# A change to a kernel

A Trainium2 kernel in Tile. Each change is traced through the code before it is run; then its result is given, and at the end why.

## The inputs

From the reference program:

~~~python
kernel_name = 'mk_cond_seq_d1_seqx_r2_4bd396'
~~~

The reference program's inputs, by name, type and shape:

~~~text
x: float32 [8, 1024, 512]
cond_1024: float32 [8, 512]
L0_cond_Wqkv: float32 [512, 1536]
L0_cond_Wproj: float32 [512, 512]
L0_cond_bproj: float32 [512]
L0_cond_W1: float32 [512, 2048]
L0_cond_b1: float32 [2048]
L0_cond_W2: float32 [2048, 512]
L0_cond_b2: float32 [512]
L0_cond_g1: float32 [512]
L0_cond_be1: float32 [512]
L0_cond_g2: float32 [512]
L0_cond_be2: float32 [512]
L0_cond_Wada: float32 [512, 3072]
L0_cond_bada: float32 [3072]
~~~

## The kernel

This version passes the check below. Parts that the changes do not touch are left out, as marked.

~~~python
from contextlib import ExitStack
import concourse.bass as bass
import concourse.tile as tile
from concourse import mybir
from concourse.bass import ts
from concourse.masks import make_causal_mask, make_identity
from concourse._compat import with_exitstack
F32 = mybir.dt.float32
BF16 = mybir.dt.bfloat16
AF = mybir.ActivationFunctionType
ALU = mybir.AluOpType
AX = mybir.AxisListType
PSUM = bass.MemoryType.PSUM
H = 16
EPS = 1e-5
MASKED = -1e30
@with_exitstack
def kernel_body(
    ctx: ExitStack,
    tc: tile.TileContext,
    x: bass.AP,
    cond: bass.AP,
# ... lines 23 to 36 left out
):
    nc = tc.nc
    B, T, D = x.shape
    HD = W1.shape[1]
    P = 128
    hd = D // H
    scale = float(hd) ** -0.5
    TB = 512
    NTT = TB // P
    NHALF = T // TB
    NC = D // P
    NF = HD // P
    HPG = P // hd
    NMOD = 6 * NC
    NQ = HD // D
    HB = D // 2
    RING = 8
    const = ctx.enter_context(tc.tile_pool(name="const", bufs=1))
    wp = ctx.enter_context(tc.tile_pool(name="wp", bufs=RING))
    kvp = ctx.enter_context(tc.tile_pool(name="kvp", bufs=3))
    act = ctx.enter_context(tc.tile_pool(name="act", bufs=2))
    xrp = ctx.enter_context(tc.tile_pool(name="xrp", bufs=2))
    pp = ctx.enter_context(tc.tile_pool(name="pp", bufs=1))
    rowp = ctx.enter_context(tc.tile_pool(name="rowp", bufs=1))
    tmp = ctx.enter_context(tc.tile_pool(name="tmp", bufs=2))
    small = ctx.enter_context(tc.tile_pool(name="small", bufs=2))
    kept = ctx.enter_context(tc.tile_pool(name="kept", bufs=1, space=bass.MemoryType.DRAM))
    ps_st = ctx.enter_context(tc.tile_pool(name="ps_st", bufs=1, space=PSUM))
    ps_po = ctx.enter_context(tc.tile_pool(name="ps_po", bufs=1, space=PSUM))
    ps_l = ctx.enter_context(tc.tile_pool(name="ps_l", bufs=1, space=PSUM))
    ctx.enter_context(tc.manual_schedule())
    blocks = [(b, h) for b in range(B) for h in range(NHALF)]
    NB = len(blocks)
    now = {"PE": 0.0, "DVE": 0.0, "ACT": 0.0, "POOL": 0.0, "SP": 0.0, "DMA": 0.0}
    written, left = {}, {}
    shape = [None]
    pool_spans = []
    NEVER = float("inf")
    SYNC, PIPE, SWITCH, TABLE = 100, 250, 150, 1283
    COLUMN = 0.84
    ISSUE, BEGIN, LAND = 425, 1000, 1200
    table = [None]
    spent = [0.0]
    def due(reads=(), writes=()):
        t = 0.0
        for k in reads:
            t = max(t, written.get(k, 0.0))
        for k in writes:
            t = max(t, left.get(k, 0.0))
        return t
    def note(engine, ns, reads=(), writes=(), port=False):
        start = max(now[engine], due(reads, writes))
        if port:
            start = max([start] + [b for a, b in pool_spans if a <= start < b])
        end = start + ns
        now[engine] = end
        if engine == "POOL":
            pool_spans.append((start, end))
            del pool_spans[:-16]
        for k in reads:
            left[k] = max(left.get(k, 0.0), end + SYNC)
        for k in writes:
            written[k] = end + SYNC
        return end
    def note_dma(ns, reads=(), writes=(), after=0.0):
        begun = max(now["SP"], due(reads, ()), after)
        now["SP"] = begun + ISSUE
        now["DMA"] = max(begun + BEGIN, now["DMA"]) + ns
        for k in writes:
            written[k] = now["DMA"] + LAND
    def note_pe(ns, form, reads=(), writes=()):
        now["PE"] = max(now["PE"], due(reads, writes))
        if shape[0] != form:
            shape[0] = form
            now["PE"] += SWITCH
        note("PE", ns, reads)
        spent[0] += ns
        for k in writes:
            written[k] = now["PE"] + PIPE
    def note_act(ns, func, reads=(), writes=()):
        if func is not None and table[0] != func:
            table[0] = func
            ns += TABLE
        note("ACT", ns, reads, writes)
    def sooner(reads, writes, dve, act):
        t = due(reads, writes)
        return "DVE" if max(now["DVE"], t) + dve <= max(now["ACT"], t) + act else "ACT"
    margin = [1500]
    def either(out, a, b, op, reads, writes):
        n = 1
        for d in out.shape[1:]:
            n *= d
        on_dve, on_pool = 60 + 1.24 * n, 120 + 2.28 * n
        t = due(reads, writes)
        if max(now["DVE"], t) + on_dve + margin[0] < max(now["POOL"], t) + on_pool:
            nc.vector.tensor_tensor(out, a, b, op)
            note("DVE", on_dve, reads, writes, port=True)
        else:
            nc.gpsimd.tensor_tensor(out, a, b, op)
            note("POOL", on_pool, reads, writes)
    banks = [ps_l.tile([P, TB], F32, tag=f"l{i}", name=f"bank_{i}") for i in range(3)]
    live = [False] * len(banks)
    BANK = "a bank"
    def bank_at():
        free = [left.get(("l", i), 0.0) for i in range(3) if not live[i]]
        return min(free, default=NEVER)
    def lin_bank():
        i = min(
            (i for i in range(3) if not live[i]),
            key=lambda i: left.get(("l", i), 0.0),
        )
        live[i] = True
        return i
    def copy_out(dst, bank, src, writes=(), last=True):
        key = ("l", bank)
        if sooner([key], writes, 690, 585) == "DVE":
            nc.vector.tensor_copy(dst, src)
            note("DVE", 690, [key], writes)
        else:
            nc.scalar.copy(dst, src)
            note_act(585, None, [key], writes)
        live[bank] = not last
    def combine_out(out, bank, src, other, reads=(), writes=(), op=ALU.add, last=True):
        ready = due([("l", bank)], writes)
        if op is ALU.add and out is not other and max(now["DVE"], ready) > max(now["ACT"], ready) + 3500:
            nc.scalar.copy(out, src)
            note_act(585, None, [("l", bank)], writes)
            either(out, out, other, op, [*reads, *writes], writes)
        else:
            nc.vector.tensor_tensor(out, src, other, op)
            note("DVE", 690, [("l", bank), *reads], writes)
        live[bank] = not last
    def matmul(ps, lhsT, rhs, start, stop, reads=(), bank=None):
        for j in range(HPG):
            r = slice(j * hd, (j + 1) * hd)
            columns = lhsT[:, r] if len(lhsT.shape) == 2 else lhsT[:, j, :]
            nc.tensor.matmul(
                ps[r, :], columns, rhs, start=start, stop=stop, skip_group_check=True
            )
        n = 1
        for d in rhs.shape[1:]:
            n *= d
        note_pe(2 * COLUMN * n, "columns", reads, [] if bank is None else [("l", bank)])
    MM = 853
    TR = 108
    def rows_of(w, i, k):
        r0 = (i * NC + k) * P
        return w[r0 : r0 + P, :]
    def quarter(w, i, kh, fh):
        r0, f0 = kh * HB, i * D + fh * HB
        if w is W2:
            r0, f0 = kh * (HD // 2) + i * HB, fh * HB
        return w[r0 : r0 + HB, f0 : f0 + HB].rearrange("(k p) n -> p k n", p=P)
    def mlp_steps(n):
        return [("u", n, i) for i in range(NQ)] + [("d", n, part) for part in range(4)]
# ... lines 192 to 198 left out
    late = []
    for w in range(1, NB):
        n = w - 1
        m = mlp_steps(n)
        even = blocks[n][1] == 0
        rows_a = [("rows", blocks[n][0], "a")] if even else []
        rows_m = [("rows", blocks[n][0], "m")] if even else []
        own = m[:1] + ([("load_xa", w + 2)] if w + 2 < NB else []) + m[1:3]
        own += [("norm_a", w + 2)] if w + 2 < NB else []
        if w == NB - 1:
            steps = late[:2] + rows_a + [("proj", n), ("mt", n)] + late[2:]
            steps += rows_m + own + m[3:5] + [("load_xr", w)]
            late = m[5:]
        else:
            steps = late + [("v", w)] + rows_a + [("proj", n), ("mt", n), ("k", w + 1)]
            if w > 3 and blocks[w][1]:
                steps = late[:-1] + rows_a + [("proj", n), ("mt", n)] + late[-1:] + [("k", w + 1)]
            if w == 2:
                steps = late + [("v", w), ("k", w + 1)] + rows_a + [("proj", n), ("mt", n)]
            if w == 1:
                steps = rows_a + [("k", w + 1), ("proj", n), ("mt", n)]
            early_v = [("v", w + 1)] if w > 2 and not blocks[w][1] else []
            steps += early_v + [("q", w + 1)] + rows_m + own
            at = [("at", w + 2)] if w + 2 < NB else []
            if blocks[w][1] == 0:
                steps += m[3:5] + [("load_xr", w)]
                late = m[5:6] + at + m[6:]
            else:
                steps += m[3:5] + [("load_xr", w)] + m[5:6] + at
                late = m[6:]
        plan[w] = steps
    n = NB - 1
    plan[NB] = late[:-1] + [("beside", late[-1]), ("proj", n), ("mt", n)] + mlp_steps(n)
    kept_sums = {}
    column_source = {"k": (Wqkv, 1), "q": (Wqkv, 0), "v": (Wqkv, 2)}
    def by_quarters(n):
        return 0 < n < NB - 1 and (blocks[n][1])
    def source_of(step):
        kind = step[0]
        if kind == "u":
            return W1, step[-1]
        if kind == "proj":
            return Wproj, 0
        return column_source[kind]
    ORDER = ("A11", "A12", "S2", "S1", "S3", "S4", "A22")
    DOWN_ORDER = (("A11", "S1"), ("S4", "A12"), ("S2",), ("S3", "A22"))
    AT = {"A11": (0, 0), "A12": (1, 0), "A22": (1, 1)}
    FULL = {"A11": (0, 0), "A12": (1, 0), "A21": (0, 1), "A22": (1, 1)}
    RAW = ((0, 0), (1, 0), (0, 1), (1, 1))
    GATES = {"a": (2, bproj), "m": (5, b2)}
    def raw_step(step):
        return step[0] in ("k", "q", "v") and step[1] == 0
    def pieces_of(step):
        kind = step[0]
        if kind == "mod":
            return [(Wada, step[1], kh, fh) for kh, fh in RAW]
        if kind == "gates":
            return [(Wada, GATES[step[1]][0], kh, fh) for kh, fh in RAW]
        if kind == "beside":
            return pieces_of(step[1])
        if kind == "proj" and not by_quarters(step[1]):
            return [(Wproj, 0, k) for k in range(NC)]
        if kind == "d":
            return [
                (W2, i, *AT[a]) if a in AT else (W2, i, a)
                for a in DOWN_ORDER[step[2]]
                for i in range(NQ)
            ]
        if kind == "sums":
            return [(*source_of(step[1:]), kh, fh) for kh, fh in RAW]
# ... lines 269 to 273 left out
        return []
    order = [at for w in range(-1, NB + 1) for step in plan[w] for at in pieces_of(step)]
    costs = {"at": 16 * TR, "mt": 16 * TR, "gates": 4 * MM, "mod": 32 * TR}
    costs.update({kind: 14 * MM for kind in ("k", "q", "v", "u", "proj")})
    def planned_time(w):
        parts = sum(8 * MM * len(DOWN_ORDER[step[2]]) for step in plan[w] if step[0] == "d")
        return parts + sum(costs.get(step[0], 0) for step in plan[w])
    ring, used, taken = [], set(), [0]
    freed = {}
    def fetch():
        while len(ring) < len(order) and (len(ring) < RING or len(ring) - RING in used):
# ... lines 285 to 289 left out
            w = wp.tile([P, D], F32, tag="w", name=f"w_{i}")
# ... lines 291 to 298 left out
    def take(count):
        i = taken[0]
        taken[0] += count
        return list(range(i, taken[0]))
    def piece(i):
        fetch()
        assert len(ring) > i
        return ring[i]
    def release(*indices):
        used.update(indices)
        for i in indices:
            freed.setdefault(i, now["PE"])
        fetch()
    def halves(i):
        return piece(i).rearrange("p (k n) -> p k n", n=HB)
    cond_sb = tmp.tile([P, TB], F32, tag="y", name="cond_sb")[:B, :]
# ... lines 315 to 317 left out
    rows = tmp.tile([P, TB], F32, tag="y", name="rows")[:n_rows, :P]
    at, r0 = [], 0
# ... lines 320 to 323 left out
    O_G1, O_BE1, O_G2, O_BE2, O_BPROJ, O_B2, O_B1, O_BADA = at
    by_pe = {"a0", "a1", "m0", "m1", f"m{NB - 2}", f"m{NB - 1}"}
    Q = P // NTT
    def hat_tile(key):
        return tmp.tile([P, NTT, D], F32, tag="hat", name=f"hat_{key}", bufs=1)
    def load_x(n):
        b, h = blocks[n]
        rows = hat_tile(f"a{n}")
        written["hat free"] = NEVER
        for t in range(NTT):
            some = x[b, h * TB + t * P : h * TB + (t + 1) * P, :]
            if f"a{n}" in by_pe:
                nc.sync.dma_start(rows[:, t, :], some)
            else:
                nc.sync.dma_start(rows[ts(t, Q), :, :], some.rearrange("(t i) d -> i t d", i=Q))
            note_dma(3600, [], [("x", f"a{n}")])
        return rows
    x_pre = {0: load_x(0)}
    fetch()
    ident = const.tile([P, P], F32, tag="ident", name="ident")
    make_identity(nc, ident)
    mask = const.tile([P, P], F32, tag="mask", name="mask")
    make_causal_mask(nc, mask, MASKED)
    eps = const.tile([P, 1], F32, tag="eps", name="eps")
    nc.gpsimd.memset(eps, EPS)
    ones = const.tile([P, hd], F32, tag="ones", name="ones")
    nc.gpsimd.memset(ones, 1.0)
    minus_half = const.tile([P, NTT], F32, tag="minus_half", name="minus_half")
    nc.gpsimd.memset(minus_half, -0.5)
    minus_ones = const.tile([P, P], BF16, tag="minus_ones", name="minus_ones")
    nc.gpsimd.memset(minus_ones, -1.0)
    mcols = const.tile([P, NTT, P], BF16, tag="mcols", name="mcols")
    nc.gpsimd.memset(mcols, 0.0)
    ident_b = const.tile([P, P], BF16, tag="ident_b", name="ident_b")
    nc.vector.tensor_copy(ident_b, ident)
    cond_act = tmp.tile([P, TB], F32, tag="top", name="cond_act", bufs=1)[:B, :]
    nc.scalar.activation(cond_act, cond_sb, AF.Silu)
    warm = const.tile([P, 1], F32, tag="warm", name="warm")
# ... lines 362 to 366 left out
    condT = const.tile([P, NC, B], F32, tag="condT", name="condT")
# ... lines 368 to 370 left out
    cols = const.tile([P, n_rows], F32, tag="cols", name="cols")
    nc.vector.tensor_copy(cols, pcols)
    modT = const.tile([P, NMOD, B], F32, tag="modT", name="modT")
    def modulation(i):
        at = take(4)
# ... lines 376 to 395 left out
    def half(i, size):
        return slice(i * size, (i + 1) * size)
    def spread(o):
        return cols[:, o : o + NC].unsqueeze(2).to_broadcast([P, NC, B])
    def norm_columns(name, shift_at, gain_at, o_g, o_b):
        gain = const.tile([P, NC, B], F32, tag=f"gain{name}", name=f"gain{name}")
        shift = const.tile([P, NC, B], F32, tag=f"shift{name}", name=f"shift{name}")
        one_plus = small.tile([P, NC, B], F32, tag="onep", name=f"onep{name}")
        nc.vector.tensor_scalar(one_plus, modT[:, ts(gain_at, NC), :], 1.0, None, ALU.add)
        nc.vector.tensor_tensor(gain, one_plus, spread(o_g), ALU.mult)
        nc.vector.tensor_tensor(shift, one_plus, spread(o_b), ALU.mult)
        nc.vector.tensor_tensor(shift, shift, modT[:, ts(shift_at, NC), :], ALU.add)
        return gain, shift
# ... lines 409 to 411 left out
    def gates(kind):
        i, bias = GATES[kind]
        at = take(4)
# ... lines 415 to 418 left out
        b_gate = tmp.tile([P, D], F32, tag="y", name=f"b_gate_{kind}")[:B, :]
        b_out = tmp.tile([P, D], F32, tag="y", name=f"b_out_{kind}")[:B, :]
# ... lines 421 to 427 left out
        for fh in range(2):
            for k in range(NC):
# ... lines 430 to 434 left out
                )
                note_pe(2 * COLUMN * HB, "columns", [], [("l", bank)])
        release(*at)
        combine_out(b_gate, bank, ps, b_gate)
        nc.vector.tensor_tensor(b_out, b_out, b_gate, ALU.mult)
        note("DVE", 700, [], [("gate", kind)], port=True)
        for name, row in ((f"g{kind}", b_gate), (f"gb{kind}", b_out)):
            kept_rows[name] = kept.tile([B, D], F32, tag=f"kept_{name}", name=f"kept_{name}")
            nc.sync.dma_start(kept_rows[name], row)
            note_dma(200, [("gate", kind)])
    def gate_broadcasts(b, kind):
        name = f"g{kind}"
        row = rowp.tile([P, D], F32, tag=f"row{name}", name=f"row_{name}_{b}")
        nc.sync.dma_start(row, kept_rows[name][b : b + 1, :].to_broadcast([P, D]))
        gate_rows[name] = row
        note_dma(900, [], [("row", name)])
    def bias_row(n, kind):
        b = blocks[n][0]
        row = rowp.tile([P, D], F32, tag="rowgb", name=f"row_gb{kind}_{n}")
        nc.sync.dma_start(row, kept_rows[f"gb{kind}"][b : b + 1, :].to_broadcast([P, D]))
        gate_rows[f"gb{kind}"] = row
        note_dma(900, ["rowgb free"], [("row", f"gb{kind}", n)])
    jobs = []
    def add_job(job, reads, first=False):
        at = sum(1 for other in jobs if other[2]) if first else len(jobs)
        jobs.insert(at, (job, reads, first))
    def run_jobs(everything=False):
        while jobs and (
            everything or (now["DVE"] <= now["PE"] and due(jobs[0][1]) <= now["PE"])
        ):
            jobs.pop(0)[0]()
    act_jobs = []
    def run_act_jobs(everything=False):
        while act_jobs and (
            everything or (min(now["ACT"], now["DVE"]) <= now["PE"] + 1500 and due(act_jobs[0][1]) <= now["PE"])
        ):
            act_jobs.pop(0)[0]()
    pool_jobs = []
    def run_pool_jobs(everything=False):
        while pool_jobs and (
            everything or (now["POOL"] <= now["PE"] and due(pool_jobs[0][1]) <= now["PE"])
        ):
            pool_jobs.pop(0)[0]()
    excursions = []
    alone = [True]
    def excursion(job, reads, first=False):
        if alone[0]:
            job()
        else:
            excursions.insert(0 if first else len(excursions), (job, reads))
    def run_excursions(limit=None):
        n = len(excursions) if limit is None else min(limit, len(excursions))
        for _ in range(n):
            excursions.pop(0)[0]()
    def hurry():
        while jobs and due(jobs[0][1]) <= now["PE"] + 500:
            jobs.pop(0)[0]()
        while act_jobs and due(act_jobs[0][1]) <= now["PE"] + 500:
            act_jobs.pop(0)[0]()
        while excursions and due(excursions[0][1]) <= now["PE"] + 500:
            excursions.pop(0)[0]()
    hats = {}
    def normalize(tiles, key, sources):
# ... lines 498 to 500 left out
        mv = small.tile([P, NTT, 2], F32, tag="mv", name=f"mv_{key}")
        rstd = small.tile([P, NTT], F32, tag="rstd", name=f"rstd_{key}")
        offset = small.tile([P, NTT], F32, tag="offset", name=f"offset_{key}")
        def statistics(t):
            st = small.tile([P, nc.vector.BN_STATS_DIM], F32, tag="st", name=f"st_{key}_{t}")
# ... lines 506 to 518 left out
        def root():
            nc.scalar.activation(rstd, mv[:, :, 1], AF.Sqrt, bias=eps)
            note_act(300, "sqrt", [("mv", key)], [("rstd", key)])
            nc.vector.reciprocal(rstd, rstd)
            nc.vector.scalar_tensor_tensor(offset, mv[:, :, 0], -1.0, rstd, ALU.mult, ALU.mult)
            note("DVE", 360, [("rstd", key)], [("rstd", key)], port=True)
        def power():
            nc.gpsimd.tensor_scalar(rstd, mv[:, :, 1], EPS, None, ALU.add)
            nc.gpsimd.tensor_tensor(rstd, rstd, minus_half, ALU.pow)
            nc.gpsimd.tensor_scalar(offset, mv[:, :, 0], -1.0, None, ALU.mult)
            nc.gpsimd.tensor_tensor(offset, offset, rstd, ALU.mult)
            note("POOL", 1500, [("mv", key)], [("rstd", key)])
# ... lines 531 to 548 left out
    def normalize_tile(xt, key, t, source):
        mv = small.tile([P, 2], F32, tag="mv1", name=f"mv_{key}_{t}")
        rstd = small.tile([P, 1], F32, tag="rstd1", name=f"rstd_{key}_{t}")
        offset = small.tile([P, 1], F32, tag="offset1", name=f"offset_{key}_{t}")
        st = small.tile([P, nc.vector.BN_STATS_DIM], F32, tag="st", name=f"st_{key}_{t}")
# ... lines 554 to 559 left out
        def apply():
            nc.vector.reciprocal(rstd, rstd)
            nc.vector.scalar_tensor_tensor(offset, mv[:, 0:1], -1.0, rstd, ALU.mult, ALU.mult)
            note("DVE", 360, [("rstd", key, t)], [("rstd", key, t)], port=True)
            if t == 0:
                hats[key] = hat_tile(key)
            nc.scalar.activation(hats[key][:, t, :], xt, AF.Identity, bias=offset, scale=rstd)
            note_act(800, None, [("rstd", key, t)], [("hat", key, t)])
        return apply
    def turn(key, rows, xm):
        small_blocks = xm.rearrange("p c n -> p (c n)")
        by_tile = small_blocks.rearrange("p (m h t i) -> p h m t i", m=NTT, h=NC, t=NTT)
        written["blocks", key] = NEVER
        def turn_tile(t):
            into = by_tile[:, :, :, t, :]
            nc.vector.transpose(into, rows[:, t, :].rearrange("p (h m i) -> p h m i", m=NTT, i=Q))
            done = [("blocks", key)] if t == NTT - 1 else []
            note("DVE", 620, [("hat", key, t)], done)
        for t in range(NTT):
            add_job(lambda t=t: turn_tile(t), [("hat", key, t)], key[0] == "m")
        yield [("blocks", key)], []
        held = kept.tile([P, NTT * D], F32, tag=f"held_{turns[0] % 2}", name=f"held_{key}")
        turns[0] += 1
        nc.sync.dma_start(held, small_blocks)
        note_dma(2600, [("blocks", key)], [("held", key)])
        yield [("held", key)], []
        for m in range(NTT):
            some = held[:, ts(m, D)].rearrange("(a i) d -> i a d", i=Q)
            nc.sync.dma_start(rows[ts(m, Q), :, :], some)
            note_dma(1250, [("held", key)], [("turned", key)])
        yield [("turned", key)], []
    HOLDING = 8000
    turns = [0]
    def modulated(key, gain, shift, b, guards):
        for t in ("B11", "B21", "B22", "T1", "T2", "T3", "T4"):
            written[key, t] = NEVER
        turned = key not in by_pe
        if turned:
            yield [*(("hat", key, t) for t in range(NTT)), *guards], []
        else:
            yield [("hat", key, 0), *guards], [BANK]
        got = hats.pop(key)
        if key in m_tiles:
            xm, sums = m_tiles.pop(key)
        else:
            xm = act.tile([P, NC, TB], F32, tag="xm", name=f"xm_{key}")
            sums = act.tile([P, 3, 2, HB], F32, tag="t", name=f"t_{key}")
        one, two = slice(0, 2), slice(2, 4)
        left_half, right_half = slice(0, HB), slice(HB, TB)
        part = {
            "B11": xm[:, one, left_half],
            "B21": xm[:, two, left_half],
            "B22": xm[:, two, right_half],
            "T1": xm[:, one, right_half],
            "T2": sums[:, 0, :, :],
            "T3": sums[:, 1, :, :],
            "T4": sums[:, 2, :, :],
        }
        xm_of[key] = part
        at = {t: (key, t) for t in part}
        if turned:
            yield from turn(key, got, xm)
        for c in range(NC):
            if turned:
                if c:
                    yield [("turned", key)], []
                source, out = ("turned", key), xm[:, c, :].rearrange("p (a x) -> p a x", x=P)
                values = got[:, :, ts(c, P)]
                if key[0] == "m":
                    out = xm[:, c, :].rearrange("p (t a x) -> p t a x", t=2, a=NTT)
                    values = values.rearrange("p a (t x) -> p t a x", t=2)
            else:
                if c:
                    yield [("hat", key, 0)], [BANK]
                bank = lin_bank()
                source, out, values = ("l", bank), xm[:, c, :], banks[bank]
                for t in range(NTT):
                    if t:
                        yield [("hat", key, t)], []
                    nc.tensor.transpose(banks[bank][:, ts(t, P)], got[:, t, ts(c, P)], ident)
                    note_pe(TR, "whole", [("hat", key, t)], [("l", bank)])
# ... lines 641 to 664 left out
    def accumulate(pairs, reads=(), close=True, uses=(), free=False):
        yield [*reads, *(("w", i) for i in uses[:1])], [BANK]
        bank = lin_bank()
        for i, (lhsT, rhs) in enumerate(pairs):
            if i:
                yield [], []
            landed = [("w", i) for i in uses[i : i + 1]]
            matmul(banks[bank], lhsT, rhs, i == 0, close and i == len(pairs) - 1, [*reads, *landed], bank)
            if free:
                freed[uses[i]] = now["PE"]
        return bank
# ... lines 676 to 678 left out
    SUMS = (("S1", "A21", "A22", ALU.add), ("S2", "S1", "A11", ALU.subtract),
            ("S3", "A11", "A21", ALU.subtract), ("S4", "A12", "S2", ALU.subtract))
    LABEL = {id(Wqkv): "qkv", id(W1): "up", id(W2): "down", id(Wproj): "proj"}
    def keep(w, i, a, piece, reads):
        at = kept.tile([P, D], F32, tag=f"kept_{LABEL[id(w)]}_{i}_{a}", name=f"kept_{LABEL[id(w)]}_{i}_{a}")
        kept_sums[id(w), i, a] = at
        nc.sync.dma_start(at, piece)
        note_dma(680, reads)
    def weight_sums(step, part):
        w, i = source_of(step)
        stage = act.tile([P, NC, TB], F32, tag="hT", name=f"sums_{step[0]}_{i}", bufs=NQ)
        got = {"A11": part[0, 0], "A12": part[1, 0], "A21": part[0, 1], "A22": part[1, 1]}
        for j, (out, a, b, op) in enumerate(SUMS):
            got[out] = stage[:, j, :].rearrange("p (k n) -> p k n", n=HB)
            nc.gpsimd.tensor_tensor(got[out], got[a], got[b], op)
            keys = [("sums", *step, x) for x in (a, b)]
            note("POOL", 1290, keys, [("sums", *step, out)])
            keep(w, i, out, stage[:, j, :], [("sums", *step, out)])
        return got
    IN_PLACE = (("A22", "A21", "A22", ALU.add, "S1"), ("A21", "A11", "A21", ALU.subtract, "S3"),
                ("A11", "A22", "A11", ALU.subtract, "S2"), ("A12", "A12", "A11", ALU.subtract, "S4"))
    def preparation():
        todo = [(W1, i) for i in range(NQ)] + [(W2, i) for i in range(NQ)] + [(Wproj, 0)]
        loaded = []
        def load(w, i):
            stage = act.tile([P, NC, TB], F32, tag="hT", name=f"prep_{LABEL[id(w)]}_{i}", bufs=NQ)
            got = {}
            for j, kf in enumerate(RAW):
                a = next(a for a in ("A11", "A12", "A21", "A22") if FULL[a] == kf)
                got[a] = stage[:, j, :]
                nc.sync.dma_start(got[a].rearrange("p (k n) -> p k n", n=HB), quarter(w, i, *kf))
                note_dma(680, [], [("prep", LABEL[id(w)], i, a)])
            loaded.append((w, i, got, due([("prep", LABEL[id(w)], i, a) for a in got])))
# ... lines 712 to 724 left out
    def run_preparation(everything=False):
        while prepared[0] is not None:
            if not everything and (
                now["PE"] < prepared[0][1] or min(now["POOL"], now["DVE"]) > now["PE"]
            ):
                return
            try:
                prepared[0][1] = next(prepared[0][0])
            except StopIteration:
                prepared[0] = None
                written["prepared"] = 0.0
    summed = {}
    def sum_weights(step):
        at = take(4)
        part = {kf: halves(j) for kf, j in zip(RAW, at)}
        w = weight_sums(step, part)
        w.update({a: part[kf] for a, kf in AT.items()})
        summed[step] = at, w
    tail_key = [None]
    def strassen(step, x, dest, target, row, done, settled=None):
# ... lines 745 to 777 left out
        def blocks_of(bank):
            return banks[bank].rearrange("p (i n) -> p i n", n=HB)
        def partial(kind):
            return tmp.tile([P, 2, HB], F32, tag=kind, name=f"{kind}_{name}", bufs=1)
        def deliver(f, t, bank, other=None, reads=(), last=True):
            if settled is not None:
                settled(f, t, bank, blocks_of(bank), other, reads, last)
            elif other is None:
                copy_out(dest(f, t), bank, blocks_of(bank), [target], last)
            else:
                combine_out(dest(f, t), bank, blocks_of(bank), other, reads, [target], last=last)
# ... lines 789 to 792 left out
        before = tail_key[0]
# ... lines 794 to 800 left out
        u2 = partial("u2")
# ... lines 802 to 807 left out
        combine_out(u4, c, blocks_of(c), u2, [k2], [k4], last=False)
        d = yield from product("S3", "T3")
        deliver(1, 1, d, u4, [k4], False)
        key = ("tail", *step)
        def tail():
            yield from product("S4", "B22", c)
            deliver(0, 1, c, u2, [k2])
            yield from product("A22", "T4", d)
            deliver(1, 0, d, u2, [k2])
            if raw:
                release(*at)
            written[key] = 0.0
            done()
        written[key] = NEVER
        tail_key[0] = key
        start(tail())
    def project_T(step, store, pool, tag, done):
        n = step[1]
        if tag == "kT" and n == 3:
            dst = act.tile([P, NC, TB], F32, tag="hT", name=f"{tag}_early_{n}", bufs=NQ)
            done = lambda: start(move_k(n))
        else:
            dst = pool.tile([P, NC, TB], F32, tag=tag, name=f"{tag}_{n}")
        store[n] = dst
        yield from strassen(
# ... lines 833 to 836 left out
            False,
            done,
        )
    def project_v(step):
# ... lines 841 to 844 left out
        def valued_now():
            valued.add(n)
            written["v done", n] = 0.0
            if early:
                start(move_v(n))
        if early:
            v = act.tile([P, NTT, D], F32, tag="hT", name=f"v_early_{n}", bufs=NQ)
        else:
            v = kvp.tile([P, NTT, D], F32, tag="v", name=f"v_{n}", bufs=2)
# ... lines 854 to 862 left out
    def move_k(n):
        yield [("free for v", n - 1)], []
        k = kvp.tile([P, NC, TB], F32, tag="kT", name=f"kT_{n}")
        nc.sync.dma_start(k, kTs[n])
        written["kT moved", n] = now["PE"] + LANDING
        yield [("kT moved", n)], []
        kTs[n] = k
    def move_v(n):
        yield [("free for v", n)], []
        v = kvp.tile([P, NTT, D], F32, tag="v", name=f"v_{n}", bufs=2)
        nc.sync.dma_start(v, vs[n])
        written["v moved", n] = now["PE"] + LANDING
        yield [("v moved", n)], []
        vs[n] = v
    residual = {}
    y_count, y_keys = [0], {}
    def y_key(kind, new=False):
        if kind not in y_keys or new:
            y_keys[kind] = ("y", y_count[0] % 2)
            y_count[0] += 1
        return y_keys[kind]
    LANDING = 10000
    def add_to(xt, other, reads, writes, op=ALU.add):
        either(xt, xt, other, op, [*reads, *writes], writes)
    m_tiles = {}
    def project_quarters(n):
        key = f"p{n}"
        for t in range(NTT):
            written["hat", f"m{n}", t] = NEVER
        written["row", "gbm", n] = NEVER
        yield [("attended", n), ("xr begun", n)], []
        attT = qTs[n]
        one, two = slice(0, 2), slice(2, 4)
        left_half, right_half = slice(0, HB), slice(HB, TB)
        part = {
            "B11": attT[:, one, left_half],
            "B12": attT[:, one, right_half],
            "B21": attT[:, two, left_half],
            "B22": attT[:, two, right_half],
        }
        xm_of[key] = part
        at = {t: (key, t) for t in ("B11", "B12", "B21", "B22", "T1", "T2", "T3", "T4")}
        for t in part:
            written[at[t]] = written.get(("att", n), 0.0)
        for t in ("T1", "T2", "T3", "T4"):
            written[at[t]] = NEVER
        def sums_of():
            yield [("v done", n + 1)], []
            xm = act.tile([P, NC, TB], F32, tag="xm", name=f"xm_m{n}")
            sums = act.tile([P, 3, 2, HB], F32, tag="t", name=f"t_m{n}")
            m_tiles[f"m{n}"] = xm, sums
            part["T1"] = xm[:, one, left_half]
            part.update({f"T{i + 2}": sums[:, i, :, :] for i in range(3)})
            for out, a, b in (("T1", "B12", "B11"), ("T2", "B22", "T1")):
                nc.vector.tensor_tensor(part[out], part[a], part[b], ALU.subtract)
                note("DVE", 700, [at[a], at[b]], [at[out]], port=True)
            for out, a, b in (("T3", "T2", "B11"), ("T4", "B21", "T2")):
                either(part[out], part[a], part[b], ALU.subtract, [at[a], at[b]], [at[out]])
        start(sums_of())
        def settled(f, t, bank, ps, other, reads, last):
            for _ in range(2):
                if pool_jobs:
                    pool_jobs.pop(0)[0]()
            c = half(f, HB)
            gate = gate_rows["ga"][:, c].unsqueeze(1).to_broadcast([P, 2, HB])
            y = tmp.tile([P, 2, HB], F32, tag="y", name=f"y_{n}_{f}_{t}", bufs=2)
            ky = y_key("proj", True)
            if other is None:
                combine_out(y, bank, ps, gate, [("row", "ga")], [ky], ALU.mult, last=last)
            else:
                combine_out(y, bank, ps, other, reads, [ky], last=last)
                add_to(y, gate, [("row", "ga")], [ky], ALU.mult)
            keys = [("xr", n, 2 * t), ("xr", n, 2 * t + 1)]
            add_to(residual[n][:, half(t, 2), c], y, [ky], keys)
        def next_row():
            yield ["rowgb free"], []
            bias_row(n, "m")
        def done():
            run_pool_jobs(True)
            start(next_row())
            normalize(residual[n], f"m{n}", [("xr", n, t) for t in range(NTT)])
        yield from strassen(("proj", n), key, None, None, True, done, settled)
    def project_out(n):
        if by_quarters(n):
            yield from project_quarters(n)
            return
        at = take(NC)
        yield [("attended", n), ("xr begun", n)], []
        attT = qTs[n]
        tiles = [residual[n][:, t, :] for t in range(NTT)]
        last = n == NB - 1
        begun = []
        def begin(t):
            bank = yield from accumulate(
                [(attT[:, c, ts(t, P)], piece(at[c])) for c in range(NC - 1)], [("att", n)], False
            )
            begun.append(bank)
        for t, xt in enumerate(tiles):
# ... lines 961 to 976 left out
            y = tmp.tile([P, D], F32, tag="y", name=f"y_{n}_{t}", bufs=2)
# ... lines 978 to 993 left out
        def next_row():
            yield ["rowgb free"], []
            bias_row(n, "m")
# ... lines 997 to 1000 left out
    def up(step):
        _, n, q = step
        def gelu():
            for i in range(NC):
                f = q * NC + i
                nc.scalar.activation(
                    hT[:, i, :], hT[:, i, :], AF.Gelu, bias=cols[:, O_B1 + f : O_B1 + f + 1]
                )
                k = q // 2 + 1
                note_act(590, "gelu", [("h", n, q)], [(n, f"B{k}1"), (n, f"B{k}2"), ("g", n, q)])
        def finished():
            if q == NQ - 1:
                written["m used", n] = 0.0
            excursion(gelu, [("h", n, q)], first=True)
        if (n, q) == (0, 0):
            yield ["prepared up"], []
        if (n, q) == (NB - 1, 0):
            yield [("down done", n - 1)], []
        written["g", n, q] = NEVER
        hT = act.tile([P, NC, TB], F32, tag="hT", name=f"hT_{n}_{q}", bufs=NQ)
# ... lines 1021 to 1030 left out
    def settle(n, f, t, y, ky):
        c = half(f, HB)
        gate = gate_rows["gm"][:, c].unsqueeze(1).to_broadcast([P, 2, HB])
        keys = [("xr", n, 2 * t), ("xr", n, 2 * t + 1)]
        add_to(y, gate, [("row", "gm")], [ky], ALU.mult)
        add_to(residual[n][:, half(t, 2), c], y, [ky], keys)
    unstored = {}
    def some_rows(of, n, t):
        b, h = blocks[n]
        rows = of[b, h * TB + 2 * t * P : h * TB + (2 * t + 2) * P, :]
        return rows.rearrange("(t p) d -> p t d", p=P)
    def store(n, t):
        unstored.setdefault(n, 2)
        def when_added():
            yield [("xr", n, 2 * t), ("xr", n, 2 * t + 1)], []
            nc.sync.dma_start(some_rows(out, n, t), residual[n][:, half(t, 2), :])
            note_dma(1500, [("xr", n, 2 * t), ("xr", n, 2 * t + 1)])
            unstored[n] -= 1
            if unstored[n] == 0:
                written["stored", n] = now["PE"]
        start(when_added())
    def load_xr(n):
        if n > 1:
            yield [("stored", n - 2)], []
        xr = xrp.tile([P, NTT, D], F32, tag="xr", name=f"xr_{n}")
# ... lines 1056 to 1063 left out
        def add(t):
            add_to(xr[:, t, :], gate_rows["gba"], [row], [("xr", n, t)])
            if t == NTT - 1:
                written["rowgb free"] = due([("xr", n, i) for i in range(NTT)])
# ... lines 1068 to 1070 left out
    def down(n, part):
        left_half, right_half = slice(0, HB), slice(HB, TB)
        at = iter(take(NQ * len(DOWN_ORDER[part])))
# ... lines 1074 to 1077 left out
        def combine(engine, out, a, b):
            for q in range(2):
                views = [hTs[n, 2 * places[o][0] + q][:, :, places[o][1]] for o in (out, a, b)]
                if engine is nc.vector:
                    engine.tensor_tensor(*views, ALU.subtract)
                    note("DVE", 1250, [(n, a), (n, b)], [(n, out)], port=True)
                else:
                    either(*views, ALU.subtract, [(n, a), (n, b)], [(n, out)])
# ... lines 1086 to 1110 left out
        def last_product(u3, next_pieces):
# ... lines 1112 to 1114 left out
            xr = residual[n]
            b, h = blocks[n]
            for m in range(2):
                nc.vector.tensor_tensor(u3[:, m, :], u3[:, m, :], gate, ALU.mult)
                nc.vector.tensor_tensor(xr[:, m, c], xr[:, m, c], u3[:, m, :], ALU.add)
                note("DVE", 800, [key("u3")], [("xr", n, m)])
            for m in range(2):
# ... lines 1122 to 1133 left out
                y = tmp.tile([P, HB], F32, tag="y", name=f"y_last_{m}")
# ... lines 1135 to 1141 left out
        def stage(kind, tag, bufs=1):
            return tmp.tile([P, 2, HB], F32, tag=tag, name=f"{kind}_d_{n}", bufs=bufs)
        def key(kind):
            return {"u1": "p1", "u3": "p1", "u5": "u4", "u2": "u2"}.get(kind) or y_key(kind)
# ... lines 1146 to 1178 left out
        else:
# ... lines 1180 to 1185 left out
            store(n, 1)
            if n == NB - 1:
                yield from last_product(u3, next_pieces=[next(at) for _ in range(NQ)])
                return
# ... lines 1190 to 1195 left out
            for q in range(NQ):
                hTs.pop((n, q))
            written["down done", n] = 0.0
    def perform(step):
        kind = step[0]
# ... lines 1201 to 1215 left out
        elif kind == "at":
            n = step[1]
            guards = [("m used", n - 3)] if n > 2 else [("v done", 0)] if n == 2 else []
            start(modulated(f"a{n}", *columns_of["a"], blocks[n][0], guards))
        elif kind == "beside":
            start(perform(step[1]))
        elif kind == "sums":
            sum_weights(step[1:])
        elif kind == "mt":
            n = step[1]
            guards = [("v done", n + 1)]
            start(modulated(f"m{n}", *columns_of["m"], blocks[n][0], guards))
        elif kind == "k":
            if step[1] != 3:
# ... lines 1230 to 1246 left out
    def linear(windows):
        for w in windows:
            for step in plan[w]:
                yield from perform(step)
    main, sides = [None, None], []
    stream = {"due": 0.0, "rate": 0.0}
    def advance(thread):
        try:
            thread[1] = next(thread[0])
        except StopIteration:
            thread[0] = None
            if thread is not main:
                sides.remove(thread)
    def start(it):
        thread = [it, None]
        sides.append(thread)
        advance(thread)
    def wait_of(need):
        reads, writes = need
        t = due(reads, [k for k in writes if k is not BANK])
        if BANK in writes:
            t = max(t, bank_at())
        return max(0.0, t - now["PE"])
    def threads():
        return sides + ([main] if main[0] is not None else [])
    def linear_wait():
        return min((wait_of(thread[1]) for thread in threads()), default=NEVER)
# ... lines 1274 to 1282 left out
        before = spent[0]
        advance(min(threads(), key=lambda thread: wait_of(thread[1])))
# ... lines 1285 to 1289 left out
    def drain():
        while threads():
            work()
    done_linear = [0.0]
    def open_main(windows, rate):
        main[0] = linear(windows)
        stream["due"] = done_linear[0] = 0.0
        stream["rate"] = rate
        advance(main)
    def until(condition):
        while not condition():
            work()
# ... lines 1302 to 1318 left out
    TRIANGLE = [[0], [1, 3], [2]]
    groups = [(n, g) for n in range(NB) for g in range(NC)]
    def score_units(n, g):
        h = blocks[n][1]
        whole = [[(qt, kh, 0, TB, g)] for kh in range(h) for qt in range(NTT)]
        for tri in TRIANGLE:
# ... lines 1325 to 1335 left out
    def weight_units(n, g):
        h = blocks[n][1]
        whole = [[(k, 0, TB, g)] for k in range(h * NTT)]
        for tri in TRIANGLE:
# ... lines 1340 to 1358 left out
    def keys_of(n, kh):
        return kTs[n - blocks[n][1] + kh]
    def diagonals(parts, sc):
        if parts[-1][4] == parts[0][4]:
            first, span = parts[0][3] - P, len(parts) * P
            return span, sc[:, :, first : first + span].rearrange("p j (a c) -> p j a c", c=P)
        return 2 * P, sc.rearrange("p j (a c) -> p j a c", c=2 * P)[:, :, :, P:]
    def scores(n, g, parts):
        h = blocks[n][1]
        for gg in {part[4]: None for part in parts}:
            if (n, gg) not in maxima:
                maxima[n, gg] = small.tile([P, 2, NTT, HPG], F32, tag="mx", name=f"mx_{n}_{gg}")
# ... lines 1371 to 1381 left out
    def scores_by_heads(n, g, parts, reads):
        h = blocks[n][1]
        for some in (range(HPG - 1), range(HPG - 1, HPG)):
            step_aside(reads, [BANK])
            of = {j: lin_bank() for j in some}
            for qt, kh, c0, w, gg in parts:
                for j, bank in of.items():
# ... lines 1389 to 1396 left out
                    )
                note_pe(2 * COLUMN * w, "rows", reads, [("l", bank) for bank in of.values()])
            for j, bank in of.items():
                if parts[0][1] == h:
# ... lines 1401 to 1411 left out
    def scores_at_once(n, g, parts, reads):
        h = blocks[n][1]
        step_aside(reads, ["st"])
        sc = ps_st.tile([P, HPG, TB], F32, tag="st", name=f"sc_{n}_{g}_{parts[0][0]}_{parts[0][1]}")
        for qt, kh, c0, w, gg in parts:
            for j in range(HPG):
# ... lines 1418 to 1425 left out
                )
            note_pe(2 * COLUMN * w, "rows", reads, ["st"])
        if parts[0][1] == h:
            span, place = diagonals(parts, sc)
# ... lines 1430 to 1437 left out
    def split_maxima(n, g, h):
# ... lines 1439 to 1442 left out
        rest = small.tile([P, NTT, HPG], F32, tag="rest", name=f"rest_{n}_{g}")
# ... lines 1444 to 1459 left out
    def maxima_rows():
        while rows_due:
# ... lines 1462 to 1464 left out
            for qt in range(NTT):
                for j in range(HPG):
# ... lines 1467 to 1470 left out
                    )
            note_pe(TB * COLUMN / 2, "columns", [("rows", n, g)], [("l", bank)])
            row = tmp.tile([P, TB], BF16, tag="mrow", name=f"mrow_{n}_{g}")
            nc.scalar.copy(row, banks[bank])
# ... lines 1475 to 1480 left out
    def weights_T(n, g, parts):
        h = blocks[n][1]
        qT = qTs[n]
        reads = [("qT", n), ("kT", n)] + [("mrow", n, gg) for gg in {part[3] for part in parts}]
        step_aside(reads, ["st"])
        st = ps_st.tile([P, HPG, TB], F32, tag="st", name=f"st_{n}_{g}_{parts[0][0]}")
# ... lines 1487 to 1498 left out
        for k, c0, w, gg in parts:
            kT = keys_of(n, k // NTT)
            for j in range(HPG):
# ... lines 1502 to 1509 left out
                )
            note_pe(2.5 * COLUMN * w, "rows", reads, ["st"])
        slot = free_p.pop(0)
        pT = pp.tile([P, HPG, TB], F32, tag=f"p{slot}", name=f"pT_{n}_{g}_{parts[0][0]}")
# ... lines 1514 to 1530 left out
    def weigh(n, g, parts, pT, slot, last):
        h = blocks[n][1]
        reads = [("p", slot), ("v", n - h + parts[-1][0] // NTT)]
        step_aside(reads, ["po"] if parts[0][0] == 0 else [])
        if parts[0][0] == 0:
            outs[n, g] = ps_po.tile([P, TB], F32, tag="o", name=f"po_{n}_{g}")
        po = outs[n, g]
        for k, c0, w, _ in parts:
            v = vs[n - h + k // NTT]
            for j in range(HPG):
# ... lines 1541 to 1548 left out
                )
            note_pe(2 * COLUMN * w, "columns", reads, ["po"])
    def finish(n, g):
        run_jobs(True)
        acc, slot = totals.pop((n, g))
# ... lines 1554 to 1557 left out
        for i, (c0, w, term, held) in enumerate(terms):
            for j in range(HPG):
# ... lines 1560 to 1563 left out
                )
            note_pe(2 * COLUMN * w, "columns", [("acc", n, g), ("p", held)], [("l", bank)])
        free_p.extend([slot, *(held for *_, held in more)])
        top = tmp.tile([P, TB], F32, tag="top", name=f"top_{n}_{g}", bufs=1)
        rec = tmp.tile([P, TB], F32, tag="rec", name=f"rec_{n}_{g}", bufs=1)
# ... lines 1569 to 1571 left out
        live[bank] = False
# ... lines 1573 to 1575 left out
        def invert(i):
            some = rec[:, i * part : (i + 1) * part]
            nc.vector.reciprocal(some, some)
            note("DVE", 920, [kr], [kr])
# ... lines 1580 to 1593 left out
        def quotient():
            invert(3)
            if n == NB - 1 and g == NC - 2:
                nc.vector.tensor_tensor(qTs[n][:, g, :], top, rec, ALU.mult)
                note("DVE", 700, [kr, "top"], [("att", n)], port=True)
            else:
                nc.gpsimd.tensor_tensor(qTs[n][:, g, :], top, rec, ALU.mult)
                note("POOL", 1285, [kr, "top"], [("att", n)])
            if g == NC - 1:
                written["attended", n] = 0.0
# ... lines 1604 to 1622 left out
    def attend():
        previous = None
        for n in range(NB):
            h = blocks[n][1]
            slots = []
            mine = sum(exp_need(parts) for g in range(NC) for parts in weight_units(n, g))
# ... lines 1629 to 1674 left out
    def close(n, g, parts, pT, slot, last):
        until(lambda: n - blocks[n][1] + parts[-1][0] // NTT in valued)
        own, other = [[part for part in parts if (part[3] == g) == of] for of in (True, False)]
        weigh(n, g, own, pT, slot, last)
        if other:
            shared[n, g + 1] = other, pT, slot
        elif parts[0][0] > 0 and (n, g) != first_end:
            free_p.append(slot)
        if parts[0][0] == 0:
            totals[n, g] = (pT, slot)
            if (n, g) in shared:
                more, pT, slot = shared.pop((n, g))
                weigh(n, g, more, pT, slot, False)
                add_weights(n, g, more, pT, slot)
                if (n, g) != first_end:
                    free_p.append(slot)
        if last:
            finish(n, g)
    def next_scores():
        until(lambda: units[unit_at[0]][0] in projected)
        scores(*units[unit_at[0]])
        unit_at[0] += 1
    def pace(ns):
        stream["due"] += ns * stream["rate"]
    def exp_need(parts):
        used = parts[-1][1] + parts[-1][2]
        return 600 + 900 * used / TB
    def score_need(n, g, parts):
        ns = 300 + sum(100 + 2100 * w / TB for _, _, _, w, _ in parts)
        return ns + (150 + 550 * len(parts) if parts[0][1] == blocks[n][1] else 0)
    needs = sum(exp_need(parts) for n in range(NB) for g in range(NC) for parts in weight_units(n, g))
    needs += sum(score_need(*unit) for unit in units)
    for n in range(NB):
        written["attended", n] = NEVER
        written["v done", n] = NEVER
        written["stored", n] = NEVER
        written["down done", n] = NEVER
        written["xr begun", n] = NEVER
        written["m used", n] = NEVER
        if n > 1:
            written["free for v", n] = NEVER
        if n > 2:
            written["free for k", n] = NEVER
    for t in range(NTT):
        written["att", NB - 1, t] = NEVER
    normalize(x_pre.pop(0), "a0", [("x", "a0")] * NTT)
    run_jobs(True)
    open_main([-1], 1.0)
    until(lambda: 0 in projected)
    for _ in range(len(TRIANGLE)):
        next_scores()
    maxima_rows()
    next_scores()
    until(lambda: main[0] is None)
    alone[0] = False
    open_main(range(NB + 1), 1.0)
    open_unit = attend()
    alone[0] = True
    margin[0] = 0
    run_excursions()
    run_jobs(True)
    written["attended", NB - 1] = 0.0
    close(*open_unit)
    run_jobs(True)
    drain()
_INS = [
    "x",
    "cond_1024",
    "L0_cond_Wqkv",
    "L0_cond_Wproj",
    "L0_cond_bproj",
    "L0_cond_W1",
    "L0_cond_b1",
# ... lines 1748 to 1756 left out
_OUTS = [((8, 1024, 512), "float32")]
def kernel(**inputs):
# ... lines 1759 to 1765 left out
    for name in _INS:
        a = _np.ascontiguousarray(inputs[name])
        arrays[f"in_{name}_dram"] = a
        args.append(
            nc.dram_tensor(
# ... lines 1771 to 1773 left out
    for i, (shape, dtype) in enumerate(_OUTS):
        dt = _mybir.dt.from_np(_np.dtype(dtype))
        args.append(nc.dram_tensor(f"out_{i}_dram", shape, dt, kind="ExternalOutput").ap())
# ... lines 1777 to 1782 left out
~~~

## The check

Each version is built for the chip and then run in the instruction-level simulator with its race detector on. The run must end, and the outputs must be finite and agree with the reference within bounds. A version can fail by a data race, a semaphore race, a deadlock, NaN or inf, wrong values, a read of memory that it has not written, or a refusal by the build. The simulator fills memory that was never written with NaN and refuses most reads of bytes that still belong to an earlier tile. Tile gives a tile its slot at its first write; tiles of one tag take their slots in the order in which the code first writes them, while other ready work may be reordered; a deadlock over slots is found when the kernel is built.

## Change 1, to the kernel above

~~~diff
--- before.py
+++ after.py
@@ -72,8 +72,8 @@
     shape = [None]
     pool_spans = []
     NEVER = float("inf")
-    SYNC, PIPE, SWITCH, TABLE = 100, 250, 150, 1283
-    COLUMN = 0.84
+    SYNC, PIPE, SWITCH, TABLE = 100, 250, 151, 1283
+    COLUMN = 0.8408
     ISSUE, BEGIN, LAND = 425, 1000, 1200
     table = [None]
     spent = [0.0]
@@ -232,7 +232,7 @@
     kept_sums = {}
     column_source = {"k": (Wqkv, 1), "q": (Wqkv, 0), "v": (Wqkv, 2)}
     def by_quarters(n):
-        return 0 < n < NB - 1 and (blocks[n][1])
+        return 0 < n < NB - 1
     def source_of(step):
         kind = step[0]
         if kind == "u":
@@ -604,6 +604,8 @@
         else:
             xm = act.tile([P, NC, TB], F32, tag="xm", name=f"xm_{key}")
             sums = act.tile([P, 3, 2, HB], F32, tag="t", name=f"t_{key}")
+        if key[0] == "a":
+            written["placed", int(key[1:])] = 0.0
         one, two = slice(0, 2), slice(2, 4)
         left_half, right_half = slice(0, HB), slice(HB, TB)
         part = {
@@ -907,7 +909,7 @@
         for t in ("T1", "T2", "T3", "T4"):
             written[at[t]] = NEVER
         def sums_of():
-            yield [("v done", n + 1)], []
+            yield [("v done", n + 1), *([("placed", n + 2)] if n + 2 < NB else [])], []
             xm = act.tile([P, NC, TB], F32, tag="xm", name=f"xm_m{n}")
             sums = act.tile([P, 3, 2, HB], F32, tag="t", name=f"t_m{n}")
             m_tiles[f"m{n}"] = xm, sums
@@ -1711,6 +1713,7 @@
         written["down done", n] = NEVER
         written["xr begun", n] = NEVER
         written["m used", n] = NEVER
+        written["placed", n] = NEVER
         if n > 1:
             written["free for v", n] = NEVER
         if n > 2:
~~~

### Trace

1. The hunks, in order.
   - `SWITCH` 150→151 and `COLUMN` 0.84→0.8408: cost-model numbers only. They shift host-side interleaving and touch no tile.
   - `by_quarters(n)`: loses the odd-half condition, so `proj` of even n joins. It touches `pieces_of`, `project_out`, the `wp` ring, and tags `xm`, `t`, `y` and the Strassen partials.
   - `modulated`: for an "a" key, sets `written["placed", n]` once `xm` and `sums` are named.
   - `sums_of`: also waits for `("placed", n + 2)` when n+2 < NB.
   - Setup: `written["placed", n] = NEVER`.

2. Counts: `out` is (8,1024,512), so B=8, T=1024, D=512, NHALF=2, NB=16, NC=4. `by_quarters` was true for 1,3,…,13 and is now true for 1…14. New: 2,4,…,14.

3. Do the weight pieces agree? `order` and `project_out` both call `by_quarters`, so both switch together. `proj` 1 was already Strassen and precedes every new user, so the kept Wproj sums exist by then. Part of `pieces_of` is left out. Nothing wrong shows.

4. Can `placed` be waited for without ever being set? For n=1, `("at", 3)` is in window 1 and `proj` 1 in window 2. For n=2, `("at", 4)` sits in the `late` list of window 2 and starts at the head of window 3, before `proj` 2. For n=4, window 5 runs `late[:-1]` = d1, at 6, d2, before `proj` 4. For n=13, at 15 comes from window 13. For n=14, 16 < 16 is false, so no wait. The at-guard `("m used", n-1)` comes from up steps of window n. `NEVER` is written before `open_main([-1])`, so a0 does not lose its mark. No circular wait here.

5. Slots of `xm` and `t`, two each: at n+2 follows the use of m n-1, and m n follows `("v done", n + 1)`. For even n, v n+1 is either the early v of window n or, at n=2, `("v", 3)` ahead of `proj` 2. Both holders can be released. This closes.

6. Is m14 usable, being in `by_pe`? m1 is also in `by_pe` and already takes `project_quarters` with `normalize`. `m_tiles` is filled, and `modulated` pops it. Gate row `ga` is loaded by `rows_a` just before `proj` of even n. Closed as far as printed.

7. What surrounds an even `proj` in the plan? `mlp_steps` gives u0..u3, d0..d3, so `m[6:]` is d2, d3. For w even, `late = m[5:6] + at + m[6:]`. For w > 3 and odd, `steps = late[:-1] + rows_a + [("proj", n), ("mt", n)] + late[-1:]`. Window 5 therefore runs d1(3), at 6, d2(3), proj(4), mt(4), d3(3). Window 15 uses `late[:2]`, giving d1(13), d2(13), proj(14), then d3(13). Window 3 is exempt: `late` is complete before `proj` 2.

8. Does anything live across d2→d3? `DOWN_ORDER` puts S2 alone in part 2, with S3 and A22 in part 3. Strassen's scheme needs the sum holding S2's product when S3 is added. `down` stages partials through `tmp.tile(..., tag=tag, bufs=bufs)` with bufs=1 by default, and its keys map u1, u3→"p1", u5→"u4", u2→"u2". The calls choosing the tags are left out, but these keys name the same buffers as `strassen`.

9. Does `proj` now claim those tags? `project_quarters` ends in `yield from strassen(...)`, where `u2 = partial("u2")` and `u4` are `tmp` tiles with bufs=1. Formerly an even `proj` used `accumulate` and `y` tiles. Its position between d2 and d3 took no such slot. Each quartered odd `proj` follows the whole of `late`, d3 included.

10. Following window 5: d2(3) writes its u2, to be read in d3(3). `proj` 4 then first-writes a new u2 in the single slot. That write must wait for the old tile's last reader, which `manual_schedule` leaves later in the same order, behind `proj` 4's products and combines. Neither can advance. Does a printed guard force d3 first? `sums_of` waits only for v and placed, and `strassen` reads `tail_key`, a Strassen tail. `("down done", n - 1)` guards only `up` at NB-1, exactly where `beside` lets d3 overlap. d3 is also behind `proj` in the same main generator, so even a hidden host guard on down would stall.

11. Forecast: the cost constants, `placed` and the `xm`/`t` order hold. The fault is single-slot partials of an unfinished down product being claimed by the newly Strassen-formed `proj` 4, first in window 5. A circular slot wait found at build is expected. The residual doubt is the unseen tag choice in `down`.

Verdict before the run: it deadlocks (chance of passing: 21 in 100).

### Result

The version deadlocked.

~~~text
DeadlockException: Deadlock detected!
Tile u2_proj_4_12401 (needed by I-12402, InstTensorTensor from kernel.py::166) is waiting for a slot of tag 'u2' of pool 'tmp' (bufs=1); all of that tag's slots are held by u2_d_3_12333.
Tile w_393_12471 (needed by I-12472, InstDMACopy from kernel.py::293) is waiting for a slot of tag 'w' of pool 'wp' (bufs=8); all of that tag's slots are held by w_385_12178, w_386_12205, w_387_12244, w_388_12262, w_389_12331, w_390_12381, w_391_12419, w_392_12421.
If the tiles on a line above must be live at the same time, raise bufs= for their tag or give some of them another tag.
  line 1780, in kernel: with _tile.TileContext(nc) as tc:
~~~

## Trying a fix

Steps 7 to 10 found this: u2_d_3_12333 holds the only u2 slot when u2_proj_4_12401 is written, and the full wp ring, waiting with w_393_12471, is stalled behind it. Window 15 splits down 13 around proj 14 likewise, so both orders must finish down first.

~~~diff
--- before.py
+++ after.py
@@ -207,5 +207,5 @@
         own += [("norm_a", w + 2)] if w + 2 < NB else []
         if w == NB - 1:
-            steps = late[:2] + rows_a + [("proj", n), ("mt", n)] + late[2:]
+            steps = late + rows_a + [("proj", n), ("mt", n)]
             steps += rows_m + own + m[3:5] + [("load_xr", w)]
             late = m[5:]
@@ -213,5 +213,5 @@
             steps = late + [("v", w)] + rows_a + [("proj", n), ("mt", n), ("k", w + 1)]
             if w > 3 and blocks[w][1]:
-                steps = late[:-1] + rows_a + [("proj", n), ("mt", n)] + late[-1:] + [("k", w + 1)]
+                steps = late + rows_a + [("proj", n), ("mt", n)] + [("k", w + 1)]
             if w == 2:
                 steps = late + [("v", w), ("k", w + 1)] + rows_a + [("proj", n), ("mt", n)]
~~~

All four down parts now precede each Strassen proj, as they already do for odd n and n=2, so u2's last reader is issued before its slot is reclaimed. Weight order and use both follow plan, hence stay matched. No tile or space is added. The remaining risk is a second wait hidden behind this one, such as the hat, xm or t slots around an even proj, or left-out handling of m14. Chance of passing: 69 in 100.

The patched version passed the check.

The pass confirms the order of parts and clears the doubts over `hat`, `xm`, `t` and m14; the patched version was not run on a chip. The patch cures the fault and keeps the whole widening. It gives up d3 as work placed between an even `proj` and what follows, in odd windows from 5. The message showed only window 5; the window 15 hunk was not run alone, so its need is not proven.

## Why change 1 failed

The rule is one slot per bufs=1 tag until its holder's last use, here a read, is done, whatever part of the product that use is in. That `u2_d_3_12333` holds the one slot comes from the message, and that a tile takes its slot at its first write comes from the check's text; the order comes from `plan`, kept by `manual_schedule`.

Before the change, even n took `accumulate` and `y` tiles, which need no `u2`, so the split of `late` was harmless. Each quartered odd n followed the whole of `late`.

On a chip. The build stops while the instructions are being ordered, so no program exists and nothing reaches a chip.

The trace in hindsight. The forecast was right, for the right cause. Steps 7, 9 and 10 decide the case and hold.

Step 8 inferred the tags of `down` from the printed `key` map because the calling lines are left out; the message confirms `u2`, while the shared `u4` stays unproven. The patched version keeps the `placed` lines and quarters all n from 1 to 14, so its pass bears out steps 3 to 6 in the check. The trace did not foresee the `wp` line of the message.

To carry over. When a condition widens which steps take a path with bufs=1 partials, list in the plan every place where such a step now falls between two parts of another product that keeps a partial of the same tag live, including plan entries that split a list such as `late[:-1]` and `late[-1:]`.
